# A change to a kernel

A Trainium2 kernel in Tile for eight cores. Each change is traced through the code before it is run; then its result is given, and at the end why.

## The inputs

From the reference program:

~~~python
kernel_name = 'mk_macaron_d1_jaxref_r4_912a2f'
_drawn_inputs = setup_float32
def setup_float32(seed: int=0):
    np.random.seed(seed)
    _w = jnp.asarray
    def _L0_attn_setup():
        import jax, jax.numpy as jnp
        import numpy as np
        D_MODEL = 256
        B, S = (4, 512)
        key = jax.random.key(0)
        k1, k2, k3 = jax.random.split(key, 3)
        scale = 1.0 / np.sqrt(D_MODEL)
        x = jax.random.normal(k1, (B, S, D_MODEL), dtype=jnp.float32)
        Wq = jax.random.normal(k2, (D_MODEL, D_MODEL), dtype=jnp.float32) * scale
        bq = jnp.zeros((D_MODEL,), dtype=jnp.float32)
        Wk = jax.random.normal(k3, (D_MODEL, D_MODEL), dtype=jnp.float32) * scale
        bk = jnp.zeros((D_MODEL,), dtype=jnp.float32)
        return {'x': x, 'Wq': Wq, 'bq': bq, 'Wk': Wk, 'bk': bk}
    _L0_attn_in = _L0_attn_setup()
    def _L0_ffn_setup():
        import jax, jax.numpy as jnp
        import numpy as np
        BLOCK = 16
        _GRID = jnp.array([0.0, 0.5, 1.0, 1.5, 2.0, 3.0, 4.0, 6.0], dtype=jnp.float32)
        _MID = jnp.array([0.25, 0.75, 1.25, 1.75, 2.5, 3.5, 5.0], dtype=jnp.float32)
        def fp4_quant_dequant(x):
            shape = x.shape
            xb = x.reshape(shape[:-1] + (shape[-1] // BLOCK, BLOCK))
            scale = jnp.max(jnp.abs(xb), axis=-1, keepdims=True) / 6.0
            scale = jnp.maximum(scale, jnp.float32(1e-12))
            xn = xb / scale
            idx = jnp.searchsorted(_MID, jnp.abs(xn))
            q = _GRID[idx] * jnp.sign(xn) * scale
            return q.reshape(shape)
        def fp4_linear(x, w):
            xq = fp4_quant_dequant(x)
            wq = fp4_quant_dequant(w)
            return jnp.einsum('bsk,nk->bsn', xq, wq)
        key = jax.random.key(0)
        k1, k2, k3, k4 = jax.random.split(key, 4)
        H, I = (256, 704)
        x = jax.random.normal(k1, (4, 1024, H), dtype=jnp.float32)
        w_gate = jax.random.normal(k2, (I, H), dtype=jnp.float32) * 0.02
        w_up = jax.random.normal(k3, (I, H), dtype=jnp.float32) * 0.02
        w_down = jax.random.normal(k4, (H, I), dtype=jnp.float32) * 0.02
        return {'x': x, 'w_gate': w_gate, 'w_up': w_up, 'w_down': w_down}
    _L0_ffn_in = _L0_ffn_setup()
    _d = {'L0_attn_x': _L0_attn_in['x'], 'L0_attn_Wq': _L0_attn_in['Wq'], 'L0_attn_bq': _L0_attn_in['bq'], 'L0_attn_Wk': _L0_attn_in['Wk'], 'L0_attn_bk': _L0_attn_in['bk'], 'L0_ffn_w_gate': _L0_ffn_in['w_gate'], 'L0_ffn_w_up': _L0_ffn_in['w_up'], 'L0_ffn_w_down': _L0_ffn_in['w_down']}
    _x0 = _d['L0_attn_x']
    _d['L0_attn_x'] = jax.random.normal(jax.random.fold_in(jax.random.key(0), 1), (32, 512, 256), dtype=_x0.dtype)
    del _x0
    return _d
def setup_float32(seed=0):
    import zlib
    import numpy as np
    out = dict(_drawn_inputs(seed))
    spreads = {'L0_attn_bq': (0.0, 0.8), 'L0_attn_bk': (0.0, 0.8)}
    factors = {'L0_ffn_w_gate': 2.695}
    for name, (base, spread) in spreads.items():
        noise = np.random.default_rng([zlib.crc32(name.encode()), seed]).standard_normal(out[name].shape)
        drawn = base * np.exp(spread * noise) if base else spread * noise
        out[name] = jnp.asarray(drawn.astype(out[name].dtype))
    for name, factor in factors.items():
        out[name] = (out[name] * factor).astype(out[name].dtype)
    return out
def setup_inputs():
    return {k: jnp.asarray(v).astype(jnp.bfloat16) for k, v in setup_float32(0).items()}
~~~

## The kernel

This version passes the check below.

~~~python
import concourse.bass as bass
from concourse import mybir
from concourse.masks import make_identity
dt = mybir.dt
ALU = mybir.AluOpType
AF = mybir.ActivationFunctionType
AX = mybir.AxisListType
PSUM = bass.MemoryType.PSUM
BF = dt.bfloat16
F32 = dt.float32
D = 256
FF = 704
NB = 4
NT = 4
S = 512
P14 = float(2.0 ** 14)
RND = float(1.5 * 2.0 ** 32)
EPS = 1e-5
FLOOR = 1e-12
def input_shard_spec():
    c8 = ("core_a", "core_b", "hbm")
    return {
        "L0_attn_x": (c8, None, None),
        "L0_ffn_w_gate": (("core_b", "hbm"), "core_a"),
        "L0_ffn_w_up": (("core_b", "hbm"), "core_a"),
        "L0_ffn_w_down": ("hbm", ("core_a", "core_b")),
    }
PE_COL = 0.5
START = {"PE": 2000, "ACT": 3500, "DVE": 1500, "POOL": 1900, "NET": 0, "SP": 0}
class Plan:
    def __init__(self, caps, banks):
        self.ops, self.caps, self.banks = [], caps, banks
        self.bank_of = {}
    def op(self, eng, dur, fn, r=(), w=(), use=(), prio=0.0):
        self.ops.append(dict(eng=eng, dur=dur, fn=fn, r=list(r), w=list(w), use=list(use), prio=prio, i=len(self.ops)))
    @staticmethod
    def lat(a, b):
        if a == "NET":
            return 0
        if a == b:
            return {"DVE": 65, "ACT": 150, "POOL": 90, "PE": 0}.get(a, 0)
        if a == "PE":
            return 200
        return 160
    def schedule(self):
        writers, done, users = {}, {}, {}
        for o in self.ops:
            for t in o["w"]:
                writers[t] = writers.get(t, 0) + 1
            for u in o["use"]:
                users[u] = users.get(u, 0) + 1
        for o in self.ops:
            for t in o["r"]:
                assert t in writers, t
        t_eng = dict(START)
        ends = {}
        slots = {c: [] for c in self.caps}
        holder = {}
        live = {}
        left = list(self.ops)
        order = []
        def bank_options(u):
            for opt in self.banks[u[0]]:
                t = 0
                for k in opt:
                    prev = holder.get(k)
                    if prev is not None:
                        if users[prev] > 0:
                            t = None
                            break
                        t = max(t, ends[prev])
                if t is not None:
                    yield t, opt
        def resource_time(o):
            t = 0
            for u in o["use"]:
                if u in live:
                    continue
                c = u[0]
                if c in self.banks:
                    opts = list(bank_options(u))
                    if not opts:
                        return None
                    t = max(t, min(opts)[0] + 170)
                else:
                    s = slots[c]
                    if len(s) >= self.caps[c]:
                        old = s[len(s) - self.caps[c]]
                        if users[old] > 0:
                            return None
                        t = max(t, ends[old] + 150)
            return t
        while left:
            best = None
            per = {}
            for o in left:
                rt = 0
                for t in o["r"]:
                    if writers[t] > 0:
                        rt = None
                        break
                    for (tt, e) in done[t]:
                        v = tt + self.lat(e, o["eng"])
                        if v > rt:
                            rt = v
                if rt is None:
                    continue
                q = resource_time(o)
                if q is None:
                    continue
                st = max(t_eng[o["eng"]], rt, q)
                per.setdefault(o["eng"], []).append((st, o["prio"], o["i"], o))
            assert per, [(o["eng"], o["r"], o["use"]) for o in left[:12]]
            for e, c in per.items():
                m = min(x[0] for x in c)
                x = min((x for x in c if x[0] <= m + 60), key=lambda x: (x[1], x[2]))
                if best is None or x[0] < best[0]:
                    best = x
            st, _, _, o = best
            end = st + o["dur"]
            t_eng[o["eng"]] = end
            for u in o["use"]:
                if u not in live:
                    live[u] = True
                    if u[0] in self.banks:
                        opt = min(bank_options(u), key=lambda x: (max(x[0] + 170, st), self.banks[u[0]].index(x[1])))[1]
                        for k in opt:
                            holder[k] = u
                        self.bank_of[u] = opt[0]
                    else:
                        slots[u[0]].append(u)
                users[u] -= 1
                ends[u] = max(ends.get(u, 0), end)
            for t in o["w"]:
                writers[t] -= 1
                done.setdefault(t, []).append((end, o["eng"]))
            order.append((st, o))
            left.remove(o)
        self.makespan = max(t_eng.values())
        self.busy = {e: sum(o["dur"] for _, o in order if o["eng"] == e) for e in t_eng}
        return [o for _, o in sorted(order, key=lambda x: (x[0], x[1]["i"]))]
def kernel(tc, ins, outs):
    nc = tc.nc
    x, out = ins["L0_attn_x"], outs[0]
    groups = [list(range(8))]
    V, T, P, Q = nc.vector, nc.scalar, nc.gpsimd, nc.tensor
    CAPS = {"h": 3, "sg": 3, "hy": 2, "hq": 2, "hT": 2, "xn": 2, "xq": 2, "xy": 2, "xqT": 3, "junk": 2,
            "axn": 3, "axT": 2, "qT": 2, "e": 3, "pr": 3, "pT": 2}
    BANKS = {"g": [(2, 3, 4), (5, 6, 7)], "tr": [(0,)], "dn": [(1,)], "ps": [(2,), (3,), (4,)],
             "pp": [(5,)], "pv": [(6,), (7,)], "pq": [(1,)]}
    SMALL = {"st": 16, "mv": 4, "mx44": 4, "sc44": 4, "inv44": 4, "mx8": 8, "sc8": 8, "inv8": 8, "xsf": 4, "xds": 4}
    plan = Plan(CAPS, BANKS)
    op = plan.op
    from contextlib import ExitStack
    with ExitStack() as ctx:
        const = ctx.enter_context(tc.tile_pool(name="const", bufs=1))
        big = ctx.enter_context(tc.tile_pool(name="big", bufs=1))
        small = ctx.enter_context(tc.tile_pool(name="small", bufs=6))
        psum = ctx.enter_context(tc.tile_pool(name="psum", bufs=1, space=PSUM))
        pools = {c: ctx.enter_context(tc.tile_pool(name=f"w_{c}", bufs=n)) for c, n in CAPS.items()}
        ctx.enter_context(tc.manual_schedule())
        tiles = {}
        def sb(cls, key, shape, dtype=BF):
            k = (cls, key)
            if k not in tiles:
                tiles[k] = pools[cls].tile(shape, dtype, name=cls)
            return tiles[k]
        def bank(cls, key, shape, dtype):
            k = (cls, key)
            if k not in tiles:
                tiles[k] = psum.tile(shape, dtype, name=f"{cls}_{len(tiles)}", offset=plan.bank_of[k] * 2048)
            return tiles[k]
        def sm(name, key, shape, dtype=F32):
            k = (name, key)
            if k not in tiles:
                tiles[k] = small.tile(shape, dtype, name=name, bufs=SMALL.get(name, 12))
            return tiles[k]
        wgu_raw = const.tile([88, 2, 2 * 128], BF, name="wgu_raw")
        wd_raw = const.tile([128, 176], BF, name="wd_raw")
        xin = [big.tile([128, NT, D], BF, name=f"xin{b}") for b in range(NB)]
        wqk = const.tile([128, 2, 2, D], BF, name="wqk")
        bq = const.tile([128, 2, 1], BF, name="bq")
        xv = lambda b: x[b].rearrange("(p i) d -> p i d", i=NT)
        nc.sync.dma_start(out=wgu_raw[:, 0, :], in_=ins["L0_ffn_w_gate"].rearrange("(p t) k -> p (t k)", t=2))
        nc.scalar.dma_start(out=wgu_raw[:, 1, :], in_=ins["L0_ffn_w_up"].rearrange("(p t) k -> p (t k)", t=2))
        nc.sync.dma_start(out=wd_raw[:], in_=ins["L0_ffn_w_down"].rearrange("(b j) k -> j b k", j=16))
        nc.scalar.dma_start(out=xin[0][:], in_=xv(0))
        nc.sync.dma_start(out=xin[1][:], in_=xv(1))
        nc.scalar.dma_start(out=xin[2][:], in_=xv(2))
        nc.sync.dma_start(out=xin[3][:], in_=xv(3))
        nc.sync.dma_start(out=wqk[:, 0], in_=ins["L0_attn_Wq"].rearrange("(c p) d -> p c d", p=128))
        nc.sync.dma_start(out=wqk[:, 1], in_=ins["L0_attn_Wk"].rearrange("(c p) d -> p c d", p=128))
        nc.sync.dma_start(out=bq[:], in_=ins["L0_attn_bq"].rearrange("(c p o) -> p c o", p=128, o=1))
        for nm, t in (("wgu", 2800), ("wd", 3600), ("xin0", 5200), ("xin1", 6000), ("xin2", 7000), ("xin3", 8000), ("wqk", 10000)):
            op("NET_" + nm, t, lambda: None, w=[nm])
            START["NET_" + nm] = 0
        ident = const.tile([128, 128], BF, name="ident")
        make_identity(nc, ident[:])
        mhalf = const.tile([128, NT], F32, name="mhalf")
        nc.gpsimd.memset(mhalf[:], -0.5)
        wdp = const.tile([128, 2, 64 + FF + 64], BF, name="wdp")
        nc.gpsimd.memset(wdp[:, :, 0:64], 0.0)
        nc.gpsimd.memset(wdp[:, :, 64 + FF:], 0.0)
        mine = const.tile([128, 528], BF, name="mine")
        every = const.tile([128, 8, 528], BF, name="every")
        wq_gu = const.tile([88, 512], BF, name="wq_gu")
        W = const.tile([128, 2, 2, FF], BF, name="W")
        WDa = const.tile([128, 6, D], BF, name="WDa")
        WDb = const.tile([128, 6, D], BF, name="WDb")
        A = const.tile([128, 2, D], BF, name="A")
        cvec = const.tile([128, 2], F32, name="cvec")
        wqkp = const.tile([128, 2, 2, D], BF, name="wqkp")
        x1 = [big.tile([128, NT, D], BF, name=f"x1_{b}") for b in range(NB)]
        x2c = [big.tile([128, NT, D], BF, name=f"x2c{b}") for b in range(NB)]
        ob = xin
        s1, q1, q2, mean1, nmean1 = (big.tile([128, NB, NT], F32, name=n) for n in ("s1", "q1", "q2", "mean1", "nmean1"))
        chunks = [(0, 0, 4), (1, 0, 4), (2, 0, 4), (3, 0, 2), (3, 2, 4)]
        recv = [big.tile([128, 8, (hi - lo) * D], BF, name=f"recv{k}") for k, (b, lo, hi) in enumerate(chunks)]
        coll = {}
        def open_collective(which, shared, sems):
            cm = tc.collective(replica_groups=groups, shared_outs=shared, sems=sems)
            coll[which] = (cm, cm.__enter__())
        open_collective(0, [every[:]], 1)
        def quant_weight(nm, src, n_part, G, NBK, dst, post, dep, prio):
            nblk = G * NBK
            mx, sc, inv = (const.tile([n_part, nblk], F32, name=f"{n}{nm}") for n in ("wmx", "wsc", "winv"))
            y = const.tile([n_part, nblk * 16], dt.float16, name=f"wy{nm}")
            b3 = lambda t: t.rearrange("p (b j) -> p b j", j=16)
            bc = lambda t: t.unsqueeze(2).to_broadcast([n_part, nblk, 16])
            u = y[:].bitcast(dt.uint16)
            k = lambda n: f"{n}_{nm}"
            n = nblk * 16
            op("DVE", n + 70, lambda: V.tensor_reduce(out=mx[:], in_=src.rearrange("p (b j) -> p b j", j=16), axis=AX.X,
                                                      op=ALU.max, apply_absolute_value=True), r=[dep], w=[k("mx")], prio=prio)
            op("DVE", 85, lambda: V.tensor_scalar(out=sc[:], in0=mx[:], scalar1=1.0 / 6.0, scalar2=FLOOR,
                                                  op0=ALU.mult, op1=ALU.max), r=[k("mx")], w=[k("sc")], prio=prio)
            op("DVE", 270 if nblk > 16 else 138, lambda: V.reciprocal(out=inv[:], in_=sc[:]), r=[k("sc")], w=[k("inv")], prio=prio)
            op("DVE", 80, lambda: V.tensor_scalar(out=inv[:], in0=inv[:], scalar1=1.0 / P14, scalar2=None, op0=ALU.mult),
               r=[k("inv")], w=[k("inv2")], prio=prio)
            op("POOL", 250, lambda: P.tensor_scalar(out=sc[:], in0=sc[:], scalar1=P14 * post, scalar2=None, op0=ALU.mult),
               r=[k("inv")], w=[k("sc2")], prio=prio)
            op("DVE", n + 70, lambda: V.tensor_tensor(out=b3(y[:]), in0=b3(src), in1=bc(inv[:]), op=ALU.mult),
               r=[k("inv2")], w=[k("y")], prio=prio)
            op("DVE", n // 4 + 70, lambda: V.tensor_scalar(out=u, in0=u, scalar1=255.0, scalar2=None, op0=ALU.add),
               r=[k("y")], w=[k("u1")], prio=prio)
            op("DVE", n // 4 + 70, lambda: V.tensor_scalar(out=u, in0=u, scalar1=0xFE00, scalar2=None, op0=ALU.bitwise_and),
               r=[k("u1")], w=[k("u2")], prio=prio)
            op("DVE", n + 70, lambda: V.tensor_tensor(
                out=dst.rearrange("p (g j b) -> p g b j", j=16, b=NBK),
                in0=y[:].rearrange("p (g b j) -> p g b j", j=16, b=NBK),
                in1=sc[:].rearrange("p (g b) -> p g b", b=NBK).unsqueeze(3).to_broadcast([n_part, G, NBK, 16]),
                op=ALU.mult), r=[k("u2"), k("sc2")], w=[k("wq")], prio=prio)
        quant_weight("gu", wgu_raw[:].rearrange("p g k -> p (g k)"), 88, 4, 8, wq_gu[:], 1.0, "wgu", -1000)
        quant_weight("d", wd_raw[:], 128, 1, 11, mine[:, 352:528], 0.5, "wd", -999)
        def w_transposes():
            psw = bank("tr", "psw", [128, 2, 2, 88], BF)
            for a in range(4):
                Q.transpose(psw[:, a // 2, a % 2, :], wq_gu[:, a * 128:(a + 1) * 128], ident[:88, :88])
        op("PE", 300, w_transposes, r=["wq_gu"], w=["psw"], use=[("tr", "psw")], prio=-1000)
        for gu in range(2):
            op("ACT", 220, lambda gu=gu: T.copy(
                out=mine[:, gu * 176:(gu + 1) * 176].rearrange("p (j t b) -> p t b j", t=2, b=11),
                in_=bank("tr", "psw", None, None)[:, gu].rearrange("p t (b j) -> p t b j", j=8)),
               r=["psw"], w=["mine"], use=[("tr", "psw")], prio=-1000)
        def send_weights():
            cc = coll[0][1]
            coll["inc"] = cc.remote_dma_broadcast_einops(every[:], mine[:], remote_sem=cc.sems[0], repeat="R p f -> S p R f")
        op("POOL", 100, send_weights, r=["mine", "wq_d"], w=["sent"], prio=-1000)
        def weights_arrived():
            cm, cc = coll[0]
            cc.wait_inc(cc.sems[0], coll["inc"], acquire=[every[:]])
            cm.__exit__(None, None, None)
            open_collective(1, [r[:] for r in recv], len(chunks))
        op("NET", 4500, weights_arrived, r=["sent"], w=["every"])
        for gu in range(2):
            for kk in range(2):
                op("DVE", 255, lambda gu=gu, kk=kk: V.tensor_copy(
                    out=W[:, kk, gu].rearrange("p (j r b) -> p r j b", j=16, r=4),
                    in_=every[:, 4 * kk:4 * kk + 4, gu * 176:(gu + 1) * 176].rearrange("p r (j b) -> p r j b", b=11)),
                   r=["every"], w=["W"], prio=-900)
        for h in range(2):
            op("POOL", 710, lambda h=h: P.tensor_copy(
                out=wdp[:, h, 64:64 + FF].rearrange("p (j r b) -> p r j b", j=16, r=4),
                in_=every[:, :, 352:528].rearrange("p (r h) (j b) -> p h r j b", h=2, b=11)[:, h]),
               r=["every"], w=["wdp"], prio=-900)
        for half in range(2):
            for nm, dst, off in (("a", WDa, 64), ("b", WDb, 0)):
                key = f"psd{nm}{half}"
                def tr(key=key, off=off, half=half):
                    psd = bank("tr", key, [128, 3, D], BF)
                    for q in range(3):
                        lo = off + (half * 3 + q) * 128
                        for h in range(2):
                            Q.transpose(psd[:, q, h * 128:(h + 1) * 128], wdp[:, h, lo:lo + 128], ident[:])
                op("PE", 768 * PE_COL, tr, r=["wdp"], w=[key], use=[("tr", key)], prio=-3)
                op("ACT", 691, lambda key=key, dst=dst, half=half: T.copy(
                    out=dst[:, half * 3:half * 3 + 3], in_=bank("tr", key, None, None)[:]),
                   r=[key], w=["WD"], use=[("tr", key)], prio=-3)
        for w in range(2):
            op("POOL", 2260, lambda w=w: P.tensor_copy(
                out=wqkp[:, w].rearrange("p e (c j b) -> p (e c) b j", j=16, b=8),
                in_=wqk[:, w].rearrange("p e (c b j) -> p (e c) b j", j=16, b=8)), r=["wqk", "every"], w=["wqkp"], prio=20)
        for m in range(2):
            def mm_a(m=m):
                psa = bank("dn", f"psa{m}", [128, 512], F32)
                for ec in range(2):
                    Q.matmul(psa[:, 0:D], lhsT=wqkp[:, 0, ec, m * 128:(m + 1) * 128], rhs=wqkp[:, 1, ec, :],
                             start=(ec == 0), stop=(ec == 1))
                for ec in range(2):
                    Q.matmul(psa[:, D:D + 1], lhsT=wqkp[:, 1, ec, m * 128:(m + 1) * 128], rhs=bq[:, ec, :],
                             start=(ec == 0), stop=(ec == 1))
            op("PE", 400, mm_a, r=["wqkp"], w=[f"psa{m}"], use=[("dn", f"psa{m}")], prio=35)
            def ev_a(m=m):
                psa = bank("dn", f"psa{m}", None, None)
                T.mul(out=A[:, m], in_=psa[:, 0:D], mul=1.0 / 16.0)
                T.mul(out=cvec[:, m:m + 1], in_=psa[:, D:D + 1], mul=1.0 / 16.0)
            op("ACT", 330, ev_a, r=[f"psa{m}"], w=["A"], use=[("dn", f"psa{m}")], prio=35)
        nat = lambda t: t.rearrange("p (c b j) -> p c j b", j=16, b=8)
        prm = lambda t: t.rearrange("p (c j b) -> p c j b", j=16, b=8)
        flat = lambda t: t[:].rearrange("p i d -> p (i d)")
        def rsqrt(key, r, prio):
            op("POOL", 983, lambda: P.tensor_tensor(out=sm("rstd", key, [128, NT])[:], in0=sm("ve", key, [128, NT])[:],
                                                    in1=mhalf[:], op=ALU.pow), r=[r], w=[f"rstd{key}"], prio=prio)
        def quantize(key, G, NBK, src, sc, dsc, ycls, dst, r_src, r_sc, r_dsc, w, uses, eng, prio):
            n = G * NBK * 16
            v = lambda t: t.rearrange("p (g j b) -> p g j b", j=16, b=NBK)
            bc = lambda t: t.unsqueeze(2).to_broadcast([128, G, 16, NBK])
            inv = lambda: sm(f"inv{NBK}", key, [128, G, NBK], BF)
            y = lambda: sb(ycls, key, [128, n], dt.float16)
            ru, src_use, dst_use = (ycls, key), uses[0], uses[1]
            def recip():
                with nc.allow_low_precision(reason="bf16 block scales"):
                    V.reciprocal(out=inv()[:], in_=sc()[:])
            op("DVE", G * NBK * 6.25 + 69, recip, r=[r_sc], w=[f"inv{key}"], prio=prio)
            op("DVE", n / 1.92 + 69, lambda: V.tensor_tensor(out=v(y()[:]), in0=v(src()), in1=bc(inv()[:]), op=ALU.mult),
               r=[f"inv{key}", r_src], w=[f"y{key}"], use=[ru] + src_use, prio=prio)
            def rnd():
                u = y()[:].bitcast(dt.uint16)
                V.tensor_scalar(out=u, in0=u, scalar1=RND, scalar2=-RND, op0=ALU.add, op1=ALU.add)
            op("DVE", n / 3.84 + 69, rnd, r=[f"y{key}"], w=[f"u{key}"], use=[ru], prio=prio)
            e = V if eng == "DVE" else P
            op(eng, n / 1.92 + 69 if eng == "DVE" else n * 1.95 + 75,
               lambda: e.tensor_tensor(out=v(dst()), in0=v(y()[:]), in1=bc(dsc()[:]), op=ALU.mult),
               r=[f"u{key}", r_dsc], w=[w], use=[ru] + dst_use, prio=prio)
        def blockmax(key, G, NBK, src, r, use, prio):
            op("DVE", G * NBK * 16 / 0.96 + 69, lambda: V.tensor_reduce(
                out=sm(f"mx{NBK}", key, [128, G, NBK])[:], in_=src().rearrange("p (g j b) -> p g b j", j=16, b=NBK),
                axis=AX.X, op=ALU.max, apply_absolute_value=True), r=r, w=[f"mx{key}"], use=use, prio=prio)
        def plain_scale(key, G, NBK, prio):
            op("DVE", 110, lambda: V.tensor_scalar(
                out=sm(f"sc{NBK}", key, [128, G, NBK], BF)[:], in0=sm(f"mx{NBK}", key, None)[:], scalar1=P14 / 6.0,
                scalar2=P14 * FLOOR, op0=ALU.mult, op1=ALU.max), r=[f"mx{key}"], w=[f"sc{key}"], prio=prio)
            return lambda: sm(f"sc{NBK}", key, None)
        def transposes(key, src, src_use, dcls, r, w, eng, prio):
            def tr():
                pt = bank("tr", key, [128, 2, S], BF)
                for i in range(NT):
                    for kk in range(2):
                        Q.transpose(pt[:, kk, i * 128:(i + 1) * 128], src()[:, i, kk * 128:(kk + 1) * 128], ident[:])
            op("PE", 1024 * PE_COL, tr, r=[r], w=[f"pt{key}"], use=[("tr", key)] + src_use, prio=prio)
            dst = lambda: sb(dcls, key, [128, 2, S])
            if eng == "ACT":
                op("ACT", 904, lambda: T.copy(out=dst()[:], in_=bank("tr", key, None, None)[:]),
                   r=[f"pt{key}"], w=[w], use=[("tr", key), (dcls, key)], prio=prio)
            else:
                op("DVE", 600, lambda: V.tensor_copy(out=dst()[:], in_=bank("tr", key, None, None)[:]),
                   r=[f"pt{key}"], w=[w], use=[("tr", key), (dcls, key)], prio=prio)
        def ffn1_X(b):
            prio = 20 * b - 30
            key = f"f1x{b}"
            src = xin[b]
            def stats():
                for i in range(NT):
                    V.bn_stats(out=sm("st", (b, i), [128, 6])[:], in_=src[:, i])
            def aggr():
                for i in range(NT):
                    V.bn_aggr(out=sm("mv", b, [128, NT, 2])[:, i], in_=sm("st", (b, i), None)[:])
            op("DVE", 1340, stats, r=[f"xin{b}"], w=[f"st{b}"], prio=prio)
            op("DVE", 310, aggr, r=[f"st{b}"], w=[f"mv{b}"], prio=prio)
            op("POOL", 185, lambda: P.tensor_scalar(out=sm("ve", key, [128, NT])[:], in0=sm("mv", b, None)[:, :, 1],
                                                    scalar1=EPS, scalar2=None, op0=ALU.add), r=[f"mv{b}"], w=[f"ve{key}"], prio=prio)
            rsqrt(key, f"ve{key}", prio)
            op("DVE", 73, lambda: V.scalar_tensor_tensor(
                out=sm("nmr", key, [128, NT])[:], in0=sm("mv", b, None)[:, :, 0], scalar=-1.0, in1=sm("rstd", key, None)[:],
                op0=ALU.mult, op1=ALU.mult), r=[f"rstd{key}"], w=[f"nmr{key}"], prio=prio)
            xn = lambda: sb("xn", key, [128, NT, D])
            for i in range(NT):
                s1_, s2_ = (lambda i=i: sm("rstd", key, None)[:, i:i + 1]), (lambda i=i: sm("nmr", key, None)[:, i:i + 1])
                if b < 2:
                    op("ACT", 493, lambda i=i, s1_=s1_, s2_=s2_: T.activation(
                        out=prm(xn()[:, i]), in_=nat(src[:, i]), func=AF.Identity, scale=s1_(), bias=s2_()),
                       r=[f"nmr{key}"], w=[f"xn{key}"], use=[("xn", key)], prio=prio)
                else:
                    op("POOL", 751, lambda i=i, s1_=s1_, s2_=s2_: P.tensor_scalar(
                        out=prm(xn()[:, i]), in0=nat(src[:, i]), scalar1=s1_(), scalar2=s2_(), op0=ALU.mult, op1=ALU.add),
                       r=[f"nmr{key}"], w=[f"xn{key}"], use=[("xn", key)], prio=prio)
            xq = lambda: sb("xq", key, [128, NT, D])
            blockmax(key, 8, 8, lambda: flat(xn()), [f"xn{key}"], [("xn", key)], prio)
            sc = plain_scale(key, 8, 8, prio)
            quantize(key, 8, 8, lambda: flat(xn()), sc, sc, "xy", lambda: flat(xq()), f"xn{key}", f"sc{key}", f"sc{key}",
                     f"xq{key}", ([("xn", key)], [("xq", key)]), "DVE" if b < 2 else "POOL", prio)
            transposes(key, xq, [("xq", key)], "xqT", f"xq{key}", f"xqT1_{b}", "ACT", prio)
        def ffn_pair(ph, p, base, xkey, resid, evac):
            b, pair = divmod(p, 2)
            key = f"f{ph}p{p}"
            h = lambda: sb("h", key, [128, 2, FF])
            pB, pC = base + 10 * p - 12, base + 10 * p
            Wf = W[:].rearrange("p k g f -> p k (g f)")
            for q in range(2):
                i = pair * 2 + q
                gk = ("g", f"{key}{q}")
                def mm(i=i, gk=gk):
                    g = bank(*gk, [128, 1536], F32)
                    xT = sb("xqT", xkey, None)
                    for kk in range(2):
                        for lo, hi in ((0, 512), (512, 1024), (1024, 1408)):
                            Q.matmul(g[:, lo:hi], lhsT=xT[:, kk, i * 128:(i + 1) * 128], rhs=Wf[:, kk, lo:hi],
                                     start=(kk == 0), stop=(kk == 1))
                op("PE", 2816 * PE_COL, mm, r=[f"xqT{ph}_{b}", "W"], w=[f"g{key}{q}"], use=[gk, ("xqT", xkey)], prio=pB + q)
                sg = lambda q=q: sb("sg", f"{key}{q}", [128, FF])
                op("ACT", 638 + (1300 if p == 0 and q == 0 else 0),
                   lambda gk=gk, sg=sg: T.activation(out=sg()[:], in_=bank(*gk, None, None)[:, 0:FF], func=AF.Silu),
                   r=[f"g{key}{q}"] + (["exps"] if ph == 2 else []), w=[f"sg{key}{q}"] + (["silus1"] if ph == 1 else []),
                   use=[gk, ("sg", f"{key}{q}")], prio=pB + q)
                op("DVE", 802, lambda q=q, gk=gk, sg=sg: V.tensor_tensor(
                    out=h()[:, q], in0=bank(*gk, None, None)[:, FF:2 * FF], in1=sg()[:], op=ALU.mult),
                   r=[f"g{key}{q}", f"sg{key}{q}"], w=[f"h{key}"], use=[gk, ("sg", f"{key}{q}"), ("h", key)], prio=pB + q)
            hf = lambda: h()[:].rearrange("p q f -> p (q f)")
            hq = lambda: sb("hq", key, [128, 2 * FF])
            blockmax(key, 2, 44, hf, [f"h{key}"], [("h", key)], pC)
            sc = plain_scale(key, 2, 44, pC)
            last = ph == 2 and p == 7
            quantize(key, 2, 44, hf, sc, sc, "hy", lambda: hq()[:], f"h{key}", f"sc{key}", f"sc{key}", f"hq{key}",
                     ([("h", key)], [("hq", key)]), "DVE" if last else "POOL", pC)
            hT = lambda: sb("hT", key, [128, 11, 128])
            for lo, hi in ((0, 6), (6, 11)):
                tk = ("tr", f"{key}t{lo}")
                def tr(lo=lo, hi=hi, tk=tk):
                    ht = bank(*tk, [128, 6, 128], BF)
                    for k in range(lo, hi):
                        Q.transpose(ht[:, k - lo], hq()[:, k * 128:(k + 1) * 128], ident[:])
                op("PE", (hi - lo) * 128 * PE_COL, tr, r=[f"hq{key}"], w=[f"ht{key}{lo}"], use=[tk, ("hq", key)], prio=pC + 5)
                op("ACT", (hi - lo) * 107 + 50, lambda lo=lo, hi=hi, tk=tk: T.copy(
                    out=hT()[:, lo:hi], in_=bank(*tk, None, None)[:, 0:hi - lo]),
                   r=[f"ht{key}{lo}"], w=[f"hT{key}{lo}"], use=[tk, ("hT", key)], prio=pC + 5)
            dk = ("dn", key)
            for q in range(2):
                def mm2(q=q):
                    dn = bank(*dk, [128, 2, D], F32)
                    Q.matmul(dn[:, q], lhsT=ident[:], rhs=resid(b, pair * 2 + q), start=True, stop=False)
                    WDq = WDb if q else WDa
                    for k in range(6):
                        Q.matmul(dn[:, q], lhsT=hT()[:, 5 * q + k], rhs=WDq[:, k], start=False, stop=(k == 5))
                op("PE", 7 * 256 * PE_COL, mm2, r=["WD", f"hT{key}0"] + ([f"hT{key}6"] if q else []), w=[f"dn{key}{q}"],
                   use=[dk, ("hT", key)], prio=pC + 5)
            for q in range(2):
                evac(b, pair * 2 + q, lambda q=q: bank(*dk, None, None)[:, q], f"dn{key}{q}", dk, pC + 6)
        def ffn1_evac(b, i, dn, r, dk, prio):
            op("ACT", 357, lambda: T.activation(out=x1[b][:, i], in_=dn(), func=AF.Copy, accum_out=s1[:, b, i:i + 1]),
               r=[r], w=[f"x1_{b}"], use=[dk], prio=prio)
            jk = ("junk", f"a{b}{i}")
            op("ACT", 357, lambda: T.activation(out=sb(*jk, [128, D])[:], in_=dn(), func=AF.Square, accum_out=q1[:, b, i:i + 1]),
               r=[r], w=[f"x1_{b}"], use=[dk, jk], prio=prio)
        def attn_X(b):
            prio = 80 + 10 * b - 25
            key = f"ax{b}"
            def moments():
                V.tensor_scalar(out=mean1[:, b], in0=s1[:, b], scalar1=1.0 / D, scalar2=None, op0=ALU.mult)
                V.tensor_scalar(out=nmean1[:, b], in0=s1[:, b], scalar1=-1.0 / D, scalar2=None, op0=ALU.mult)
                V.tensor_tensor(out=sm("m2", b, [128, NT])[:], in0=mean1[:, b], in1=mean1[:, b], op=ALU.mult)
                V.scalar_tensor_tensor(out=sm("ve0", b, [128, NT])[:], in0=q1[:, b], scalar=1.0 / D, in1=sm("m2", b, None)[:],
                                       op0=ALU.mult, op1=ALU.subtract)
            op("DVE", 400, moments, r=[f"x1_{b}"], w=[f"mom{b}"], prio=prio)
            op("POOL", 185, lambda: P.tensor_scalar(out=sm("ve", key, [128, NT])[:], in0=sm("ve0", b, None)[:], scalar1=0.0,
                                                    scalar2=EPS, op0=ALU.max, op1=ALU.add), r=[f"mom{b}"], w=[f"ve{key}"], prio=prio)
            rsqrt(key, f"ve{key}", prio)
            op("DVE", 73, lambda: V.tensor_tensor(out=sm("nmr", key, [128, NT])[:], in0=nmean1[:, b], in1=sm("rstd", key, None)[:],
                                                  op=ALU.mult), r=[f"rstd{key}"], w=[f"nmr{key}"], prio=prio)
            xn = lambda: sb("axn", b, [128, NT, D])
            for i in range(NT):
                op("POOL", 527, lambda i=i: P.tensor_scalar(
                    out=xn()[:, i], in0=x1[b][:, i], scalar1=sm("rstd", key, None)[:, i:i + 1],
                    scalar2=sm("nmr", key, None)[:, i:i + 1], op0=ALU.mult, op1=ALU.add),
                   r=[f"nmr{key}"], w=[f"axn{b}"], use=[("axn", b)], prio=prio)
            transposes(key, xn, [("axn", b)], "axT", f"axn{b}", f"axT{b}", "DVE", prio)
            for m in range(2):
                pk = ("pq", f"{b}{m}")
                def mm(m=m, pk=pk):
                    pq = bank(*pk, [128, S], F32)
                    for kk in range(2):
                        Q.matmul(pq[:], lhsT=A[:, kk, m * 128:(m + 1) * 128], rhs=sb("axT", key, None)[:, kk, :],
                                 start=(kk == 0), stop=(kk == 1))
                op("PE", 1024 * PE_COL, mm, r=[f"axT{b}", "A"], w=[f"pq{b}{m}"], use=[pk, ("axT", key)], prio=prio)
                op("ACT", 571, lambda m=m, pk=pk: T.activation(
                    out=sb("qT", b, [128, 2, S])[:, m], in_=bank(*pk, None, None)[:], func=AF.Identity, bias=cvec[:, m:m + 1]),
                   r=[f"pq{b}{m}"], w=[f"qT{b}"], use=[pk, ("qT", b)], prio=prio)
        def attn_tile(u):
            b, i = divmod(u, NT)
            pS, pO = 80 + 2.5 * u - 5, 80 + 2.5 * u
            sk = ("ps", u)
            def scores():
                ps = bank(*sk, [128, S], F32)
                for kk in range(2):
                    Q.matmul(ps[:], lhsT=sb("qT", b, None)[:, kk, i * 128:(i + 1) * 128],
                             rhs=sb("axT", f"ax{b}", None)[:, kk, :], start=(kk == 0), stop=(kk == 1))
            op("PE", 1024 * PE_COL, scores, r=[f"qT{b}", f"axT{b}"], w=[f"ps{u}"], use=[sk, ("qT", b), ("axT", f"ax{b}")], prio=pS)
            op("DVE", 602, lambda: V.tensor_reduce(out=sm("nm", u, [128, 1])[:], in_=bank(*sk, None, None)[:], axis=AX.X,
                                                   op=ALU.max, negate=True), r=[f"ps{u}"], w=[f"nm{u}"], use=[sk], prio=pS)
            e = lambda: sb("e", u, [128, S])
            op("ACT", 571 + (1300 if u == 0 else 0), lambda: T.activation(
                out=e()[:], in_=bank(*sk, None, None)[:], func=AF.Exp, bias=sm("nm", u, None)[:], accum_out=sm("rs", u, [128, 1])[:]),
               r=[f"nm{u}", "silus1"], w=[f"e{u}", "exps"], use=[sk, ("e", u)], prio=pS)
            op("DVE", 75, lambda: V.reciprocal(out=sm("ri", u, [128, 1])[:], in_=sm("rs", u, None)[:]), r=[f"e{u}"], w=[f"ri{u}"], prio=pS)
            pr = lambda: sb("pr", u, [128, S])
            op("POOL", 659, lambda: P.tensor_scalar(out=pr()[:], in0=e()[:], scalar1=sm("ri", u, None)[:], scalar2=-2.0 / S,
                                                    op0=ALU.mult, op1=ALU.add), r=[f"ri{u}"], w=[f"pr{u}"],
               use=[("e", u), ("pr", u)], prio=pS)
            pk, vk = ("pp", u), ("pv", u // 2)
            def tr():
                pp = bank(*pk, [128, NT, 128], BF)
                for t in range(NT):
                    Q.transpose(pp[:, t], pr()[:, t * 128:(t + 1) * 128], ident[:])
            op("PE", 512 * PE_COL, tr, r=[f"pr{u}"], w=[f"pp{u}"], use=[pk, ("pr", u)], prio=pO)
            pT = lambda: sb("pT", u, [128, NT, 128])
            op("DVE", 335, lambda: V.tensor_copy(out=pT()[:], in_=bank(*pk, None, None)[:]), r=[f"pp{u}"], w=[f"pT{u}"],
               use=[pk, ("pT", u)], prio=pO)
            def mm():
                pv = bank(*vk, [128, 2, D], F32)[:, i % 2]
                xn = sb("axn", b, None)
                Q.matmul(pv, lhsT=ident[:], rhs=xn[:, i], start=True, stop=False)
                Q.matmul(pv, lhsT=ident[:], rhs=x1[b][:, i], start=False, stop=False)
                for t in range(NT):
                    Q.matmul(pv, lhsT=pT()[:, t], rhs=xn[:, t], start=False, stop=(t == NT - 1))
            op("PE", 1536 * PE_COL, mm, r=[f"pT{u}"], w=[f"pv{u}"], use=[vk, ("pT", u), ("axn", b)], prio=pO)
            op("ACT", 357, lambda: T.activation(out=x2c[b][:, i], in_=bank(*vk, None, None)[:, i % 2], func=AF.Identity,
                                                bias=nmean1[:, b, i:i + 1]), r=[f"pv{u}"], w=[f"x2_{u}", f"x2c{b}"], use=[vk], prio=pO)
            jk = ("junk", f"b{u}")
            op("ACT", 357, lambda: T.activation(out=sb(*jk, [128, D])[:], in_=x2c[b][:, i], func=AF.Square,
                                                accum_out=q2[:, b, i:i + 1]), r=[f"x2_{u}"], w=[f"q2_{b}"], use=[jk], prio=pO + 1)
        def ffn2_X(b):
            prio = 120 + 20 * b - 30
            key = f"f2x{b}"
            op("POOL", 185, lambda: P.tensor_scalar(out=sm("ve", key, [128, NT])[:], in0=q2[:, b], scalar1=1.0 / D, scalar2=EPS,
                                                    op0=ALU.mult, op1=ALU.add), r=[f"q2_{b}"], w=[f"ve{key}"], prio=prio)
            rsqrt(key, f"ve{key}", prio)
            op("DVE", 73, lambda: V.scalar_tensor_tensor(
                out=sm("fl", key, [128, NT])[:], in0=sm("ve", key, None)[:], scalar=P14 * FLOOR, in1=sm("rstd", key, None)[:],
                op0=ALU.mult, op1=ALU.mult), r=[f"rstd{key}"], w=[f"fl{key}"], prio=prio)
            src = lambda: flat(x2c[b])
            blockmax(key, 8, 8, src, [f"x2c{b}"], [], prio)
            tok = lambda t: t[:].rearrange("p (i c) b -> p i (c b)", c=2)
            row = lambda t: t[:].unsqueeze(2).to_broadcast([128, NT, 16])
            op("DVE", 140, lambda: V.scalar_tensor_tensor(
                out=tok(sm("xsf", key, [128, 8, 8])), in0=tok(sm("mx8", key, None)), scalar=P14 / 6.0, in1=row(sm("fl", key, None)),
                op0=ALU.mult, op1=ALU.max), r=[f"mx{key}", f"fl{key}"], w=[f"xsf{key}"], prio=prio)
            op("DVE", 140, lambda: V.tensor_tensor(out=tok(sm("xds", key, [128, 8, 8], BF)), in0=tok(sm("xsf", key, None)),
                                                   in1=row(sm("rstd", key, None)), op=ALU.mult), r=[f"xsf{key}"], w=[f"xds{key}"], prio=prio)
            xq = lambda: sb("xq", key, [128, NT, D])
            quantize(key, 8, 8, src, lambda: sm("xsf", key, None), lambda: sm("xds", key, None), "xy", lambda: flat(xq()),
                     f"x2c{b}", f"xsf{key}", f"xds{key}", f"xq{key}", ([], [("xq", key)]), "POOL", prio)
            transposes(key, xq, [("xq", key)], "xqT", f"xq{key}", f"xqT2_{b}", "DVE", prio)
        def ffn2_evac(b, i, dn, r, dk, prio):
            op("ACT", 357, lambda: T.activation(
                out=ob[b][:, i].rearrange("p (c b j) -> p c b j", j=16, b=8), in_=dn().rearrange("p (c j b) -> p c b j", j=16, b=8),
                func=AF.Identity, bias=mean1[:, b, i:i + 1]), r=[r], w=[f"o{b}{i}"], use=[dk], prio=prio)
        for b in range(NB):
            ffn1_X(b)
            ffn_pair(1, 2 * b, 0, f"f1x{b}", lambda b, i: nat(xin[b][:, i]), ffn1_evac)
            ffn_pair(1, 2 * b + 1, 0, f"f1x{b}", lambda b, i: nat(xin[b][:, i]), ffn1_evac)
        for b in range(NB):
            attn_X(b)
            for i in range(NT):
                attn_tile(b * NT + i)
        for b in range(NB):
            ffn2_X(b)
            ffn_pair(2, 2 * b, 120, f"f2x{b}", lambda b, i: x2c[b][:, i], ffn2_evac)
            ffn_pair(2, 2 * b + 1, 120, f"f2x{b}", lambda b, i: x2c[b][:, i], ffn2_evac)
        outv = out.rearrange("(r b) (p i) d -> b p r i d", r=8, i=NT)
        for k, (b, lo, hi) in enumerate(chunks):
            def send(k=k, b=b, lo=lo, hi=hi):
                cc = coll[1][1]
                coll[f"inc{k}"] = cc.remote_dma_broadcast_einops(
                    recv[k][:], ob[b][:, lo:hi].rearrange("p i d -> p (i d)"), remote_sem=cc.sems[k], repeat="R p f -> S p R f")
            def store(k=k, b=b, lo=lo, hi=hi):
                cc = coll[1][1]
                cc.wait_inc(cc.sems[k], coll[f"inc{k}"], acquire=[recv[k][:]])
                nc.sync.dma_start(out=outv[b][:, :, lo:hi, :], in_=recv[k][:].rearrange("p r (i d) -> p r i d", d=D))
            op("POOL", 100, send, r=[f"o{b}{i}" for i in range(lo, hi)], w=[f"sent{k}"], prio=0)
            op("SP", 100, store, r=[f"sent{k}"], w=[f"stored{k}"], prio=300)
        for o in plan.schedule():
            o["fn"]()
        coll[1][0].__exit__(None, None, None)
        print("PLAN", plan.makespan, {e: round(v) for e, v in plan.busy.items() if not e.startswith("NET")})
~~~

## The check

Each version is built for the chip and then run in the instruction-level simulator with its race detector on. The run must end, and the outputs must be finite and agree with the reference within bounds. A version can fail by a data race, a semaphore race, a deadlock, NaN or inf, wrong values, a read of memory that it has not written, or a refusal by the build. The simulator fills memory that was never written with NaN and refuses most reads of bytes that still belong to an earlier tile. Tile gives a tile its slot at its first write; tiles of one tag take their slots in the order in which the code first writes them, while other ready work may be reordered; a deadlock over slots is found when the kernel is built.

## Change 1, to the kernel above

~~~diff
--- before.py
+++ after.py
@@ -1,5 +1,6 @@
 import concourse.bass as bass
 from concourse import mybir
+from concourse.libnrt import PhysicalAddress, get_dma_mask_from_physical, logical_to_physical_core_id
 from concourse.masks import make_identity
 dt = mybir.dt
 ALU = mybir.AluOpType
@@ -579,12 +580,23 @@
         for k, (b, lo, hi) in enumerate(chunks):
             def send(k=k, b=b, lo=lo, hi=hi):
                 cc = coll[1][1]
-                coll[f"inc{k}"] = cc.remote_dma_broadcast_einops(
-                    recv[k][:], ob[b][:, lo:hi].rearrange("p i d -> p (i d)"), remote_sem=cc.sems[k], repeat="R p f -> S p R f")
+                for arm in tc.SwitchCoreId([mybir.EngineType.Pool]):
+                    r = arm.logical % 8
+                    phys = [logical_to_physical_core_id(arm.logical - r + s, arm.node_id_4, trn_type="TRN2") for s in range(8)]
+                    masks = [get_dma_mask_from_physical(p, phys[0]) for p in phys]
+                    if r == 0:
+                        cc.wait_entry_barrier(synchronizes=[recv[k][:]])
+                        cc.wait_inc(cc.sems[k], sum(bin(m).count("1") for m in masks[1:]), acquire=[recv[k][:]])
+                    else:
+                        pa = PhysicalAddress.from_phys(phys[0])
+                        cc.remote_dma(recv[k][:, r], ob[b][:, lo:hi].rearrange("p i d -> p (i d)"), remote_sem=cc.sems[k],
+                                      pid=pa.pnc, routing_id=arm.pa.rid, dma_engine_mask=masks[r])
             def store(k=k, b=b, lo=lo, hi=hi):
                 cc = coll[1][1]
-                cc.wait_inc(cc.sems[k], coll[f"inc{k}"], acquire=[recv[k][:]])
-                nc.sync.dma_start(out=outv[b][:, :, lo:hi, :], in_=recv[k][:].rearrange("p r (i d) -> p r i d", d=D))
+                nc.scalar.dma_start(out=outv[b][:, 0, lo:hi, :], in_=ob[b][:, lo:hi])
+                for arm in tc.SwitchCoreId([mybir.EngineType.SP]):
+                    if arm.logical % 8 == 0:
+                        nc.sync.dma_start(out=outv[b][:, 1:, lo:hi, :], in_=recv[k][:, 1:].rearrange("p r (i d) -> p r i d", d=D))
             op("POOL", 100, send, r=[f"o{b}{i}" for i in range(lo, hi)], w=[f"sent{k}"], prio=0)
             op("SP", 100, store, r=[f"sent{k}"], w=[f"stored{k}"], prio=300)
         for o in plan.schedule():
~~~

### Trace

1. The diff, in order.
- Import: adds `PhysicalAddress`, `get_dma_mask_from_physical`, `logical_to_physical_core_id`.
- `send`: the broadcast of `ob[b][:, lo:hi]` into every core's `recv[k]` becomes a Pool-side switch over core ids. Arm r = 0 does an entry barrier and a `wait_inc` on `cc.sems[k]`; arms r = 1..7 do one `remote_dma` into `recv[k][:, r]` of core 0.
- `store`: the `wait_inc` goes. Every core stores its own `ob` to row 0 of `outv[b]` from the ACT queue, and an SP-side switch stores rows 1..7 from `recv[k]` on core 0 only.
- Pools, tags, PSUM banks, `START` and the `op(...)` declarations stay as they were.

2. Names. `logical_to_physical_core_id` and the other two are used only inside `send`. In `masks = [get_dma_mask_from_physical(p, phys[0]) for p in phys]` the comprehension's `p` is local. `r` is a plain integer in each arm. The defaults `k=k, b=b, lo=lo, hi=hi` bind the loop variables, and `coll[1][1]` is read when the closure runs. No name is unbound. Whether these library functions accept those arguments is not shown by the printed lines.

3. Shapes in `send`. `recv[k]` is `[128, 8, (hi - lo) * D]`.
- k = 0: (0, 0, 4), so `recv[0][:, r]` is [128, 1024]; the source `ob[0][:, 0:4]` flattened is [128, 1024].
- k = 2: the same with b = 2.
- k = 4: (3, 2, 4), so the destination is [128, 512] and the source `ob[3][:, 2:4]` is [128, 512].
Both sides are bf16 SBUF with partitions in dim 0. Each sender uses its own r, so seven destinations in core 0 are disjoint, and slot 0 is left unwritten.

4. Is slot 0 of `recv[k]` read unwritten? The store reads `recv[k][:, 1:]`, so slots 1..7 only. Row 0 of the output comes from `in_=ob[b][:, lo:hi]`, written by `ffn2_evac` before this op. On core 0, r = 0, so row 0 is its own batch block, which matches `c8` sharding of `L0_attn_x` by core. The broadcast with `repeat="R p f -> S p R f"` put core R in slot R, and the new slot index is the same r. Closed.

5. Does the receiving count match? Arm 0 waits for `sum(bin(m).count("1") for m in masks[1:])`. Sender r passes `dma_engine_mask=masks[r]`, and both sides compute that mask from `(phys[r], phys[0])`. So the sum runs over the same seven masks.
If each engine posts one increment, as the Trainium skill says of DMA completion (each participating engine's last descriptor is a strongly ordered +1), the sum is the full count, and only the full count means all data landed. Whether `remote_dma` raises the remote semaphore by exactly the mask's bit count is not shown.
Each chunk has its own `cc.sems[k]`, five semaphores from `len(chunks)`, so no increment of chunk 1 can fill the count of chunk 0.

6. Is `recv[k]` read before arrival? The SP store follows `send` through `r=[f"sent{k}"]` in emission order. Inside arm 0, `wait_inc(..., acquire=[recv[k][:]])` marks `recv[k]` as obtained on the Pool side, and the SP `dma_start` reads those bytes. Tile orders this read after the recorded acquire of the same bytes. The acquire is in one arm of a switch and the read in one arm of another; both are taken exactly when `arm.logical % 8 == 0`, so on core 0 the wait runs before the read. On other cores neither happens.

7. Can core 0's Pool hang? Its `wait_inc` now sits at the place of `send`, ahead of later Pool work such as the remaining quantize products. Pool stops there for chunk k until the seven peers send.
The data of the peers' chunk k depends only on their own `o{b}{i}` values and, in the opening collective, on the weights already exchanged. No peer waits for data from core 0 in collective 1, so there is no cycle in data.
Trip k = 0: core 0 waits, the peers compute block 0, send and go on. Trip k = 4: last, no Pool work depends on it. The cost is a stall on core 0, not a deadlock.

8. Is the entry barrier paired? Core 0 calls `cc.wait_entry_barrier(synchronizes=[recv[k][:]])` once per chunk, while arms 1..7 call only `remote_dma`. A sender that did not wait could write core 0's SBUF before its collective is open.
The bytes themselves are safe: `recv{k}` is a tile of `big` with `bufs=1`, and no other line writes it. The remaining question is an early increment of the semaphore on core 0. Peers reach chunk 0 only after both FFNs and attention, long after the collective opens in `weights_arrived`, but time is not an order. Whether `remote_dma` performs the sender's half itself is decided in the builder; the printed lines do not show it.

9. Is the new ACT DMA legal? `nc.scalar.dma_start(out=outv[b][:, 0, lo:hi, :], in_=ob[b][:, lo:hi])` moves [128, hi-lo, 256] from SBUF to DRAM, bf16 on both sides, no cast, so HWDGE suffices. ACT wrote `ob` just before, and Tile adds the completion wait on those writes. `ob = xin`, but the last reader of `xin[b]` as input is FFN1's residual matmul, long before. Nothing later writes `ob[b][:, lo:hi]`, so the concurrent `remote_dma` read and this read do not conflict.

10. DRAM overlap. Row 0 from ACT and rows 1..7 from SP are disjoint in `r`, and chunks 3 and 4 are disjoint in `i` (0:2 and 2:4). The SP pattern is [128, 7, hi-lo, 256] on both sides: for k = 4, 7 × 2 × 256 from [128, 7, 512]. Shapes agree.

11. What do cores 1..7 leave in `out`? They store their own block to row 0 and nothing to rows 1..7. In the earlier version every core wrote all eight rows. If the check compares every core's copy, those rows are unwritten there, giving NaN, and row 0 is another batch's block. If the check reads the first core's output, core 0 is complete: 8 rows × 4 batches × 512 tokens. The listing has no output sharding specification, and the check text speaks only of "the outputs". What decides is not shown.

12. The weight collective is closed in `weights_arrived` before collective 1 opens, unchanged. The final `coll[1][0].__exit__` still closes all five semaphores after all ops are emitted.

13. Weighing. On core 0 every row has a writer before its store, counts match the masks, slots match, and no cycle appears. The riskiest new access is the SP read of `recv[k][:, 1:]`, closed by `wait_inc(..., sum(...), acquire=[recv[k][:]])`. What stays open is the partial output on cores 1..7 (NaN if compared), then the senders' half of the entry barrier. Neither is shown as a fault by the printed lines, so the forecast is a pass with moderate confidence.

Verdict before the run: it passes the check (chance of passing: 66 in 100).

### Result

The version passed the check.

## Why change 1 passed

A near version read memory that it had not written, or went out of bounds:

~~~text
concourse.bass_interp.WorkerFailure: Worker process crashed during simulation: 6 (exit code 1), 7 (exit code 1), 8 (exit code 1)
Worker 6 raised RuntimeError: Attempt to read data for sbuf tensor recv0_206 (id: 39) accessed memory that's partially uninitialized
(The other workers' errors are in this exception's `raised`, and on stderr.)
~~~

From that version to this one:

~~~diff
--- before.py
+++ after.py
@@ -594,6 +594,8 @@
             def store(k=k, b=b, lo=lo, hi=hi):
                 cc = coll[1][1]
-                V.tensor_copy(out=recv[k][:, 0], in_=ob[b][:, lo:hi].rearrange("p i d -> p (i d)"))
-                nc.sync.dma_start(out=outv[b][:, :, lo:hi, :], in_=recv[k][:].rearrange("p r (i d) -> p r i d", d=D))
+                nc.scalar.dma_start(out=outv[b][:, 0, lo:hi, :], in_=ob[b][:, lo:hi])
+                for arm in tc.SwitchCoreId([mybir.EngineType.SP]):
+                    if arm.logical % 8 == 0:
+                        nc.sync.dma_start(out=outv[b][:, 1:, lo:hi, :], in_=recv[k][:, 1:].rearrange("p r (i d) -> p r i d", d=D))
             op("POOL", 100, send, r=[f"o{b}{i}" for i in range(lo, hi)], w=[f"sent{k}"], prio=0)
             op("SP", 100, store, r=[f"sent{k}"], w=[f"stored{k}"], prio=300)
~~~

The easiest place to break was the read of `recv[k]` on the senders. `send` now pushes only to core 0: arms 1 to 7 call `cc.remote_dma(recv[k][:, r], ...)` with `phys[0]` as target, so on cores 1 to 7 nothing ever writes their own `recv[k]`. The line that keeps this right is `if arm.logical % 8 == 0:` around the SP store.

The near version lacks that line. Every core copied its block into `recv[k][:, 0]` and then stored all of `recv[k][:]`. On a core other than 0, slots 1 to 7 had no writer. The message fits: "recv0_206" is "partially uninitialized", with slot 0 filled by the `V.tensor_copy`. The reporting workers are likely non-zero cores; the message does not map them.

On core 0 the seven slots 1 to 7 have seven senders, slot 0 is left out by `recv[k][:, 1:]`, and row 0 comes from `ob`. By the tools' rule, `wait_inc` by default executes nothing itself: it makes core 0's later read of the `acquire=` buffer wait for the announced count. That read follows the join of the switch, so it waits for the largest total over the arms, which is core 0's. The rule deciding the near failure, no read of unwritten bytes, comes from the message and the check. A chip run was not run.

The trace in hindsight. The forecast was right. Step 6 decided it: the read is gated to core 0, where the slots arrive, and "On other cores neither happens".

Two steps hold false words. Step 7: "Pool stops there for chunk k until the seven peers send" and "a stall on core 0" are untrue, since `wait_inc` holds no engine by default; its no-cycle conclusion stands. Step 6: "the wait runs before the read" should be that the SP read itself waits for the count.

Steps 5, 8 and 11 left doubts to unseen lines. The pass shows that this check accepts the mask-bit count, the explicit `wait_entry_barrier` call written only in arm 0, and rows 1 to 7 unwritten by cores 1 to 7.

To carry over. When a broadcast to all cores becomes a push to one core, check on every other core that no remaining read still covers slots of the receive buffer that nothing writes there, and that the receiver's read skips the slot nobody sends or the receiver fills that slot itself.
